# A change to a kernel

A Trainium2 kernel in Tile. Each change is traced through the code before it is run; then its result is given, and at the end why.

## The inputs

From the reference program:

~~~python
kernel_name = 'mk_hybrid_d1_jaxref_r8_bd9ab5'
~~~

The reference program's inputs, by name, type and shape:

~~~text
L0_attn_a_x: float32 [4, 1024, 256]
L0_attn_a_lora_start_indices: int32 [4]
L0_attn_a_Wq: float32 [256, 256]
L0_attn_a_Aq: float32 [4, 16, 256]
L0_attn_a_Bq: float32 [4, 256, 16]
L0_attn_a_Wk: float32 [256, 256]
L0_attn_a_Ak: float32 [4, 16, 256]
L0_attn_a_Bk: float32 [4, 256, 16]
L0_attn_a_Wv: float32 [256, 256]
L0_attn_a_Av: float32 [4, 16, 256]
L0_attn_a_Bv: float32 [4, 256, 16]
L0_attn_a_Wo: float32 [256, 256]
L0_attn_a_Ao: float32 [4, 16, 256]
L0_attn_a_Bo: float32 [4, 256, 16]
L0_attn_b_w_in: float32 [256, 1288]
L0_attn_b_conv_w: float32 [768, 4]
L0_attn_b_conv_b: float32 [768]
L0_attn_b_dt_bias: float32 [8]
L0_attn_b_A_log: float32 [8]
L0_attn_b_D: float32 [8]
L0_attn_b_norm_w: float32 [512]
L0_attn_b_w_out: float32 [512, 256]
L0_ffn_Wr: float32 [256, 4]
L0_ffn_br: float32 [4]
L0_ffn_Wg: float32 [4, 256, 1024]
L0_ffn_Wu: float32 [4, 256, 1024]
L0_ffn_Wd: float32 [4, 1024, 256]
~~~

## The kernel

This version passes the check below. Parts that the changes do not touch are left out, as marked.

~~~python
import math
from contextlib import ExitStack
from itertools import chain, count
import numpy as np
import concourse.bass as bass
import concourse.tile as tile
from concourse import mybir
from concourse._compat import with_exitstack
F32 = mybir.dt.float32
F32R = mybir.dt.float32r
I32 = mybir.dt.int32
AF = mybir.ActivationFunctionType
ALU = mybir.AluOpType
AX = mybir.AxisListType
P = 128
NB, SEQ, D = 4, 1024, 256
NBLK = SEQ // P
NH, DK = 16, 16
HG = NH // 4
NLORA, RANK = 4, 16
LR = NLORA * RANK
NE, DFF = 4, 1024
DIN, DST, DCONV, NMH, HD = 512, 128, 4, 8, 64
NCC = (DIN + 2 * DST) // P
EPS = 1e-5
MASKED = -1e30
TB = 512
NTOK = NB * SEQ
W_ROW = 2 * D + 2
FT = 256
NT = NTOK // FT + NE - 1
REG = NTOK + FT
OOB = 1 << 24
def bcast(ap, axis, n):
    a = ap.unsqueeze(axis)
    shape = list(a.shape)
    shape[axis] = n
    return a.to_broadcast(shape)
@with_exitstack
def hybrid_block(ctx: ExitStack, tc: tile.TileContext, t, out: bass.AP):
    nc = tc.nc
    keep = ctx.enter_context(tc.tile_pool(name="keep", bufs=1))
    psum_now = {}
    def psum_pool(name, two, one):
        pool = tc.tile_pool(name=name, bufs=1, space=bass.MemoryType.PSUM)
        psum_now.update(two=two, one=one)
        return pool
    def ps2(name):
        return psum_now["pool"].tile([P, 2, 512], F32, tag="two", name=name, bufs=psum_now["two"])
    def ps1(name):
        return psum_now["pool"].tile([P, 512], F32, tag="one", name=name, bufs=psum_now["one"])
    mats = keep.tile([P, 2, P], F32, tag="mats", name="mats")
    nc.sync.dma_start(mats, t["mats"].rearrange("m p c -> p m c"))
    ident, tri = mats[:, 0, :], mats[:, 1, :]
    ones = keep.tile([P, P], F32, tag="ones", name="ones")
    nc.vector.memset(ones, 1.0)
    wr = keep.tile([P, 2, NE], F32, tag="wr", name="wr")
    br = keep.tile([P, NE], F32, tag="br", name="br")
    nc.gpsimd.dma_start(wr, t["Wr"].rearrange("(k p) e -> p k e", p=P))
    nc.gpsimd.dma_start(br, t["br"].partition_broadcast(P))
    def counted(shape, pattern, name, base=0, by_partition=0):
        i = keep.tile([P, *shape], I32, tag=f"{name}_i", name=f"{name}_i")
        nc.gpsimd.iota(i, pattern=pattern, base=base, channel_multiplier=by_partition)
        f = keep.tile([P, *shape], F32, tag=name, name=name)
        nc.vector.tensor_copy(f, i)
        return f
# ... lines 67 to 71 left out
    token_no = keep.tile([P, NTOK // P], I32, tag="token_no", name="token_no")
    nc.gpsimd.iota(token_no, pattern=[[P, NTOK // P]], base=0, channel_multiplier=1)
    goes_on = keep.tile([P, NE, 4], F32, tag="goes_on", name="goes_on")
    nc.vector.memset(goes_on, 1.0)
    nc.vector.memset(goes_on[:, :, 0:1], 0.0)
    def evacuate(n, dst, src):
        if n % 2:
            nc.scalar.copy(dst, src)
        else:
            nc.vector.tensor_copy(dst, src)
    def rsqrt(v, name):
        n = v.shape[1]
        bits = keep.tile([P, n], I32, tag=f"rs_bits{n}", name=f"rs_bits_{name}", bufs=2)
        y = bits.bitcast(F32)
        u = keep.tile([P, n], F32, tag=f"rs_u{n}", name=f"rs_u_{name}", bufs=2)
        nc.vector.tensor_single_scalar(bits, v.bitcast(I32), 1, op=ALU.logical_shift_right)
        nc.vector.tensor_scalar(bits, bits, -1.0, float(0x5F3759DF), op0=ALU.mult, op1=ALU.add)
        for i in range(3):
            nc.vector.tensor_tensor(u, y, y, ALU.mult)
            nc.vector.scalar_tensor_tensor(u, u, -0.5, v, op0=ALU.mult, op1=ALU.mult)
            nc.vector.scalar_tensor_tensor(v if i == 2 else y, u, 1.5, y, op0=ALU.add, op1=ALU.mult)
    def silu2(dst, src, t):
        nc.scalar.activation(t, src, AF.Tanh, scale=0.5)
        nc.vector.scalar_tensor_tensor(dst, t, 1.0, src, op0=ALU.add, op1=ALU.mult)
    def layernorm(pool, xs, xln, name):
        n = xs.shape[1]
        stats = pool.tile([P, n, 6], F32, tag="ln_stats", name=f"stats_{name}", bufs=2)
        mv = pool.tile([P, n, 2], F32, tag="ln_mv", name=f"mv_{name}", bufs=2)
        rstd = pool.tile([P, n], F32, tag="ln_rstd", name=f"rstd_{name}", bufs=2)
# ... lines 101 to 105 left out
        shift = pool.tile([P, n], F32, tag="ln_shift", name=f"shift_{name}", bufs=2)
# ... lines 107 to 111 left out
    def transposed(xln, dst, name):
        for k in range(2):
            pt = ps1(f"xT_{name}_{k}")
            for i in range(4):
                nc.tensor.transpose(pt[:, i * P : (i + 1) * P], xln[:, i, k * P : (k + 1) * P], ident)
            evacuate(k, dst[:, k, :], pt)
    sorted_rows = tc.dram_tile([NE * REG, W_ROW], F32, name="sorted_rows")
    x_mid = tc.dram_tile([NTOK, D], F32, name="x_mid")
    blank = keep.tile([P, W_ROW // 2], F32, tag="blank", name="blank")
    nc.vector.memset(blank, 0.0)
    def fill():
        for r in range(0, NE * REG, 1024):
            nc.sync.dma_start(
                sorted_rows[r : r + 1024, :].rearrange("(p i) (h w) -> p (i h) w", p=P, h=2), bcast(blank, 1, 16)
            )
            yield
    def apart(write):
        tc.declare_no_dep(write.ins, group=counts["group"], reason="rows of its own")
        tc.add_to_no_dep_group(counts["group"], write.ins)
        counts["writes"].append(write.ins.name)
    def after_writes(gather):
        for written in counts["writes"]:
            tc.add_manual_dep(
                gather.ins,
                written,
                mybir.DependencyInfo(mybir.DependencyClass.Sync, mybir.DependencyReason.DATA),
                reason="its rows",
            )
    def small(shape, tag, name, dtype=F32, bufs=2):
        return keep.tile([P, *shape], dtype, tag=tag, name=f"{tag}_{name}", bufs=bufs)
    def new_rows(name):
        return rows_from["pool"].tile([P, 4, W_ROW], F32, tag="rows", name=f"rows_{name}", bufs=rows_from["bufs"])
    rows_from = {}
    counts = {}
    def reset_counts(name):
        counts.update(group=f"rows_{name}", writes=[])
        for what, tag in (("now", "count"), ("done", "done")):
            counts[what] = small([NE], tag, name)
            nc.vector.memset(counts[what], 0.0)
    def send(rows, tok0, name):
        for _ in send_parts(rows, tok0, name):
            pass
    def send_parts(rows, tok0, name):
        xln = rows[:, :, 0:D]
# ... lines 156 to 188 left out
        before, now = counts["now"], small([NE], "count", name)
# ... lines 190 to 209 left out
        slot = small([4], "slot", name)
        nc.vector.tensor_reduce(slot, place, axis=AX.X, op=ALU.add)
        slot_i = small([4], "slot_i", name, I32)
        nc.vector.tensor_copy(slot_i, slot)
        for i in range(4):
            apart(
                nc.gpsimd.indirect_dma_start(
                    out=sorted_rows,
                    out_offset=bass.IndirectOffsetOnAxis(ap=slot_i[:, i : i + 1], axis=0),
                    in_=rows[:, i, :],
                    in_offset=None,
                )
            )
    def tile_table(name, n_tiles, last):
        cnt, done = counts["now"], counts["done"]
        n_i = small([NE], "n_i", name, I32)
        n_t = small([NE], "n_t", name)
        nc.vector.tensor_single_scalar(n_t, cnt, float(FT - 1 if last else 0), op=ALU.add)
        nc.vector.tensor_copy(n_i, n_t)
        nc.vector.tensor_single_scalar(n_i, n_i, FT.bit_length() - 1, op=ALU.logical_shift_right)
        nc.vector.tensor_copy(n_t, n_i)
        nc.vector.tensor_tensor(n_t, n_t, done, ALU.subtract)
        end = small([NE], "end", name)
        nc.vector.tensor_tensor_scan(end, ones[:, 0:NE], n_t, 0.0, op0=ALU.mult, op1=ALU.add)
        first = small([NE], "first", name)
        nc.vector.tensor_tensor(first, end, n_t, ALU.subtract)
        def table(tag):
            return small([NT, NE], tag, name, bufs=1)[:, 0:n_tiles, :]
        tiles = bcast(tile_no[:, 0:n_tiles], 2, NE)
        is_in, j, part = table("is_in"), table("j"), table("part")
        nc.vector.tensor_tensor(is_in, tiles, bcast(end, 1, n_tiles), ALU.is_lt)
        nc.vector.tensor_tensor(j, tiles, bcast(first, 1, n_tiles), ALU.subtract)
        nc.vector.tensor_single_scalar(part, j, 0.0, op=ALU.is_ge)
        nc.vector.tensor_tensor(is_in, is_in, part, ALU.mult)
        nc.vector.tensor_tensor(j, j, bcast(done, 1, n_tiles), ALU.add)
        nc.vector.tensor_single_scalar(j, j, float(FT), op=ALU.mult)
        def summed(value, tag):
            r = small([NT], tag, name)[:, 0:n_tiles]
            nc.vector.tensor_tensor(part, value, is_in, ALU.mult)
            nc.vector.tensor_reduce(r, part, axis=AX.X, op=ALU.add)
            return r
        expert = summed(bcast(which, 1, n_tiles), "expert")
        left = table("left")
        nc.vector.tensor_tensor(left, bcast(cnt, 1, n_tiles), j, ALU.subtract)
        limit = summed(left, "limit")
        nc.vector.tensor_tensor(left, j, bcast(region, 1, n_tiles), ALU.add)
        nc.vector.tensor_single_scalar(left, left, 1.0, op=ALU.add)
        row = summed(left, "row")
        steer = small([2, NT], "steer", name, I32)
        nc.vector.tensor_copy(steer[:, 0, 0:n_tiles], expert)
        nc.vector.tensor_copy(steer[:, 1, 0:n_tiles], row)
        over = small([NT, FT // P], "over", name, bufs=1)[:, 0:n_tiles, :]
        nc.vector.tensor_tensor(over, in_tile[:, 0:n_tiles, :], bcast(limit, 2, FT // P), ALU.is_ge)
        nc.vector.tensor_single_scalar(over, over, float(OOB), op=ALU.mult)
        over_i = small([NT, FT // P], "over_i", name, I32)
        nc.vector.tensor_copy(over_i[:, 0:n_tiles, :], over)
        if not last:
            taken, now = small([NE], "taken", name), small([NE], "done", name)
            nc.vector.tensor_scalar(taken, first, -1.0, float(n_tiles), op0=ALU.mult, op1=ALU.add)
            nc.vector.tensor_single_scalar(taken, taken, 0.0, op=ALU.max)
            nc.vector.tensor_tensor(taken, taken, n_t, ALU.min)
            nc.vector.tensor_tensor(now, done, taken, ALU.add)
            counts["done"] = now
            return steer, None, over_i
        slots = small([NT, FT // P], "slots", name, bufs=1)[:, 0:n_tiles, :]
        slots_i = small([NT, FT // P], "slots_i", name, I32, bufs=1)
        nc.vector.tensor_tensor(slots, in_tile[:, 0:n_tiles, :], bcast(row, 2, FT // P), ALU.add)
        nc.vector.tensor_tensor(slots_i[:, 0:n_tiles, :], slots, over, ALU.add)
        left_i = small([1], "left_i", name, I32)
        nc.vector.tensor_copy(left_i, end[:, NE - 1 :])
        counts["left"] = left_i
        return steer, slots_i, over_i
    pf = ctx.enter_context(tc.tile_pool(name="ffn", bufs=1))
    ffn_bufs = dict(t_rows=2, t_xT=2, t_h=4, t_to=2)
    w_places, w_taken = [(pf, 3)] * 3, count()
    def ffn_tile(n, table, dst, name):
        steer, slots, over = table
        def mine(shape, tag, name, dtype=F32):
            return pf.tile([P, *shape], dtype, tag=tag, name=f"{tag}_{name}", bufs=ffn_bufs[tag])
        def weight(shape, which):
            pool, bufs = w_places[next(w_taken) % len(w_places)]
            return pool.tile([P, *shape], F32, tag="t_w", name=f"t_{which}_{name}", bufs=bufs)
        rows = mine([FT // P, W_ROW], "t_rows", name)
        e = nc.sync.value_load(steer[0:1, 0, n : n + 1], min_val=0, max_val=NE - 1)
        if slots is None:
            row = nc.sync.value_load(steer[0:1, 1, n : n + 1], min_val=0, max_val=NE * REG - FT)
            after_writes(nc.sync.dma_start(rows, sorted_rows[bass.ds(row, FT), :].rearrange("(i p) w -> p i w", p=P)))
        else:
            nc.gpsimd.memset(rows, 0.0)
            for i in range(FT // P):
                after_writes(
                    nc.gpsimd.indirect_dma_start(
                        out=rows[:, i, :],
                        out_offset=None,
                        in_=sorted_rows,
                        in_offset=bass.IndirectOffsetOnAxis(ap=slots[:, n, i : i + 1], axis=0),
                        bounds_check=NE * REG - 1,
                        oob_is_err=False,
                    )
                )
        w = {}
        for which in ("Wg", "Wu"):
            w[which] = weight([2, DFF], which)
            nc.sync.dma_start(
                w[which], t[which].rearrange("e d f -> (e d) f")[bass.ds(e * D, D), :].rearrange("(k p) f -> p k f", p=P)
            )
        yield
        pt = ps1(f"xT_{name}").rearrange("p (k i c) -> p k i c", k=2, i=2)
        for i in range(FT // P):
            for k in range(2):
                nc.tensor.transpose(pt[:, k, i, :], rows[:, i, k * P : (k + 1) * P], ident)
        xT = mine([2, FT], "t_xT", name)
        nc.vector.tensor_copy(xT.rearrange("p k (i c) -> p k i c", i=2), pt)
        yield
        wd = weight([DFF // P, D], "Wd")
        nc.sync.dma_start(
            wd, t["Wd"].rearrange("e f d -> (e f) d")[bass.ds(e * DFF, DFF), :].rearrange("(f p) d -> p f d", p=P)
        )
        hs = []
        for q in range(DFF // P // 2):
            gu = ps2(f"gu_{name}_{q}").rearrange("p f (w c) -> p f w c", w=2)
            for i in range(2):
                f = 2 * q + i
                for j, which in enumerate(("Wg", "Wu")):
                    for k in range(2):
                        nc.tensor.matmul(
                            gu[:, i, j, :], w[which][:, k, f * P : (f + 1) * P], xT[:, k, :], start=(k == 0), stop=(k == 1)
                        )
            h = mine([2, FT], "t_h", f"{name}_{q}")
            silu2(h, gu[:, :, 0, :], h)
            nc.vector.scalar_tensor_tensor(h, h, 0.5, gu[:, :, 1, :], op0=ALU.mult, op1=ALU.mult)
            hs.append(h)
            yield
        xo = rows[:, :, D : 2 * D]
        to = mine([FT // P], "t_to", name, I32)
        nc.gpsimd.tensor_tensor(to, rows[:, :, 2 * D + 1].bitcast(I32), over[:, n, :], ALU.add)
        for i in range(FT // P):
            y = ps1(f"y_{name}_{i}")[:, 0:D]
            for f in range(DFF // P):
                nc.tensor.matmul(
                    y,
                    hs[f // 2][:, f % 2, i * P : (i + 1) * P],
                    wd[:, f, :],
                    start=(f == 0),
                    stop=(f == DFF // P - 1),
                )
            nc.vector.scalar_tensor_tensor(
                xo[:, i, :], y, rows[:, i, 2 * D : 2 * D + 1], xo[:, i, :], op0=ALU.mult, op1=ALU.add
            )
            nc.gpsimd.indirect_dma_start(
                out=dst,
                out_offset=bass.IndirectOffsetOnAxis(ap=to[:, i : i + 1], axis=0),
                in_=xo[:, i, :],
                in_offset=None,
                bounds_check=NTOK - 1,
                oob_is_err=False,
            )
            yield
    def full_tiles(n):
        return max(0, -(-(n - NE * (FT - 1)) // FT))
    def one_by_one(n_tiles, dst, name):
        table = tile_table(name, n_tiles, last=False)
        tiles = [ffn_tile(n, table, dst, f"{name}_{n}") for n in range(n_tiles)]
        if tiles:
            next(tiles[0])
            yield
            yield
            yield
        for now, after in zip(tiles, [*tiles[1:], iter(())]):
            for q in range(1 + DFF // P // 2):
                next(now)
                if q == DFF // P // 2:
                    next(after, None)
                yield
            for _ in range(FT // P):
                next(now)
                yield
    def ffn_some(n_tiles, dst, name):
        yield from in_turn(n_tiles, tile_table(name, n_tiles, last=False), dst, name)
    def in_turn(n_tiles, table, dst, name):
        yield from in_turn_of([ffn_tile(n, table, dst, f"{name}_{n}") for n in range(n_tiles)], iter(()))
    def in_turn_of(tiles, last):
        next(tiles[0])
        yield
        next(tiles[0])
        for now, after in zip(tiles, [*tiles[1:], last]):
            for q in range(DFF // P // 2):
                yield
                next(now)
                if q == 0:
                    next(after, None)
            if after is not last:
                next(after)
            for _ in range(FT // P):
                yield
                next(now)
    def ffn_rest(n_tiles, dst, name):
        table = tile_table(name, n_tiles, last=True)
        n_sure = n_tiles - (NE - 1)
        tiles = [ffn_tile(n, table, dst, f"{name}_{n}") for n in range(n_tiles)]
        yield from in_turn_of(tiles[: n_sure], tiles[n_sure])
        engines = [mybir.EngineType.PE, mybir.EngineType.Activation, mybir.EngineType.DVE, mybir.EngineType.Pool, mybir.EngineType.SP]
        left = nc.values_load(counts["left"][0:1, 0:1], engines=engines, min_val=0, max_val=NT)
        for n in range(n_sure, n_tiles):
            with tc.If(left > n):
                for _ in tiles[n]:
                    pass
            if n + 1 < n_tiles:
                next(tiles[n + 1])
    def attention(pa):
        def loaded(shape, tag, src, engine, dtype=F32):
            w = pa.tile(shape, dtype, tag=tag, name=tag)
            engine.dma_start(w, src)
            return w
        starts_i = loaded([LR, NLORA], "starts_i", t["starts"].partition_broadcast(LR), nc.scalar, I32)
        owner = loaded([LR, 1], "owner", t["owner"], nc.scalar)
        bt_qkv = loaded([LR, HG, 3, 64], "bt_qkv", t["b_qkv"], nc.scalar)
        a_qkv = loaded([LR, 3, D], "a_qkv", t["a_qkv"], nc.scalar)
        rope = amats = bt_o = a_o = wo = None
        def load_more():
            nonlocal rope, amats, bt_o, a_o, wo
            rope = loaded([P, NBLK, 2, DK], "rope", t["rope"].rearrange("(n p) w e -> p n w e", p=P), nc.sync)
            amats = loaded([P, P], "amats", t["amats"][0], nc.sync)
            bt_o = loaded([LR, D], "bt_o", t["b_o"], nc.sync)
            a_o = loaded([LR, D], "a_o", t["a_o"], nc.sync)
            wo = loaded([P, 2, D], "wo", t["w_o"].rearrange("(k p) o -> p k o", p=P), nc.sync)
        starts = pa.tile([LR, NLORA], F32, tag="starts", name="starts")
        nc.vector.tensor_copy(starts, starts_i)
        below = pa.tile([LR, NB, NLORA], F32, tag="below", name="below")
        for b in range(NB):
            nc.vector.tensor_single_scalar(below[:, b, :], starts, float(b), op=ALU.is_le)
        ids = pa.tile([LR, NB], F32, tag="ids", name="ids")
        nc.vector.tensor_reduce(ids, below, axis=AX.X, op=ALU.add)
        nc.vector.tensor_scalar(ids, ids, -1.0, 0.0, op0=ALU.add, op1=ALU.max)
        msk = pa.tile([LR, NB], F32, tag="msk", name="msk")
        nc.vector.tensor_scalar(msk, ids, owner[:, 0:1], None, op0=ALU.is_equal)
        sels = []
        for p in range(2):
            w = pa.tile([P, P], F32, tag="sel", name=f"sel_{p}", bufs=2)
            nc.gpsimd.memset(w, 0.0)
            for a in range(2):
                nc.gpsimd.memset(w[64 * a + 32 * p : 64 * a + 32 * p + 2, :], 1.0)
            r = pa.tile([P, P], F32R, tag="sel_r", name=f"sel_r_{p}", bufs=2)
            nc.vector.tensor_copy(r, w)
            sels.append(r)
        vs = []
        for i in range(3):
            v = pa.tile([P, NBLK, 3 * (DK + 1) + 32], F32, tag=f"v{i}", name=f"v{i}")
            nc.gpsimd.memset(v, 0.0)
            nc.vector.memset(v[:, :, DK : 4 * (DK + 1) : DK + 1], 1.0)
            vs.append(v)
        mm = pa.tile([P, 4, P], F32, tag="mm", name="mm")
        nc.gpsimd.memset(mm, 0.0)
        dens = tc.dram_tile([NB * HG * 2, 4 * 512], F32, name="dens")
        def merge(b, weff):
            btm = pa.tile([LR, HG, 3, 64], F32, tag="btm", name=f"btm_{b}")
            nc.vector.tensor_scalar_mul(btm, bt_qkv, msk[:, b : b + 1])
            for k in range(2):
                pm = ps2(f"merge_{b}_{k}")
                for h in range(2):
                    for w in range(3):
                        nc.tensor.matmul(
                            pm[:, h, 0:384].rearrange("p (c w e) -> p c w e", c=2, w=3)[:, :, w, :],
                            a_qkv[:, w, k * P : (k + 1) * P],
                            btm[:, 2 * h : 2 * h + 2, w, :],
                            start=True,
                            stop=True,
                        )
                nc.vector.tensor_tensor(
                    weff[:, k, :].rearrange("p (h o) -> p h o", h=2),
                    pm[:, :, 0:384],
                    weff[:, k, :].rearrange("p (h o) -> p h o", h=2),
                    ALU.add,
                )
            return weff
        def merge_o(b):
            btmo = pa.tile([LR, D], F32, tag="btmo", name=f"btmo_{b}")
            nc.vector.tensor_scalar_mul(btmo, bt_o, msk[:, b : b + 1])
            weffo = pa.tile([P, 2, D], F32, tag="weffo", name=f"weffo_{b}")
            pm = ps1(f"mergeo_{b}").rearrange("p (k o) -> p k o", k=2)
            for k in range(2):
                nc.tensor.matmul(pm[:, k, :], a_o[:, k * P : (k + 1) * P], btmo, start=True, stop=True)
            nc.vector.tensor_tensor(weffo, pm, wo, ALU.add)
            return weffo
        class Batch:
            pass
        batches = {}
        def begin(b):
            B = batches[b] = Batch()
            B.xT = pa.tile([P, 2, SEQ], F32, tag="xT", name=f"xT_{b}")
            B.o = [pa.tile([P, SEQ], F32, tag="o", name=f"o_{b}_{k}", bufs=3) for k in range(2)]
            for g in range(2):
                other = b == 0 and g == 1
                xln = pa.tile([P, 4, D], F32, tag="pe" if other else "x", name=f"x_{b}_{g}", bufs=4 if other else 1)
                nc.sync.dma_start(xln, t["x"][b, g * TB : (g + 1) * TB].rearrange("(n p) d -> p n d", p=P))
                if g == 0:
                    weff = pa.tile([P, 2, HG * 192], F32, tag="weff", name=f"weff_{b}")
                    nc.sync.dma_start(weff, t["w_qkv"].rearrange("(k p) o -> p k o", p=P))
                if b == 0:
                    yield
                layernorm(pa, xln, xln, f"a{b}_{g}")
                if g == 0:
                    B.weff = merge(b, weff)
                yield
                transposed(xln, B.xT[:, :, g * 512 : (g + 1) * 512], f"a{b}_{g}")
                yield
        def finish(b, g):
            B = batches[b]
            rows = new_rows(f"a{b}_{g}")
            nc.sync.dma_start(
                rows[:, :, D : 2 * D], t["x"][b, g * TB : (g + 1) * TB].rearrange("(n p) d -> p n d", p=P)
            )
            if g == 0:
                B.weffo = merge_o(b)
            yield
            for bp in range(2):
                po = ps1(f"po_{b}_{g}_{bp}").rearrange("p (n o) -> p n o", n=2)
                for i in range(2):
                    tok = slice((4 * g + 2 * bp + i) * P, (4 * g + 2 * bp + i + 1) * P)
                    for k in range(2):
                        nc.tensor.matmul(po[:, i, :], B.o[k][:, tok], B.weffo[:, k, :], start=(k == 0), stop=(k == 1))
                xs = rows[:, 2 * bp : 2 * bp + 2, D : 2 * D]
                nc.vector.tensor_tensor(xs, po, xs, ALU.add)
            yield
            yield from send_parts(rows, b * SEQ + g * TB, f"a{b}_{g}")
            yield
        def one_of_two(name):
            return ps2(name)[:, 0, :]
        one_now = one_of_two
        class Heads:
            def __init__(self, n):
                self.n, self.b, self.c = n, n // HG, n % HG
                self.name = f"{self.b}_{self.c}"
                self.v = vs[n % 3]
                self.q, self.k, self.mneg, self.qtok, self.ktok = {}, {}, {}, {}, {}
                self.mx = None
            def project(self, bp, by=nc.gpsimd):
                B, name = batches[self.b], f"{self.name}_{bp}"
                blks = slice(2 * bp, 2 * bp + 2)
                pp = one_now(f"qkv_{name}").rearrange("p (n o) -> p n o", n=2)
                for i in range(2):
                    tok = slice((2 * bp + i) * P, (2 * bp + i + 1) * P)
                    for k in range(2):
                        nc.tensor.matmul(
                            pp[:, i, 0:192],
                            B.xT[:, k, tok],
                            B.weff[:, k, self.c * 192 : (self.c + 1) * 192],
                            start=(k == 0),
                            stop=(k == 1),
                        )
                nc.scalar.copy(
                    self.v[:, blks, 0 : 4 * (DK + 1)].rearrange("p n (j e) -> p n j e", j=4)[:, :, :, 0:DK],
                    pp[:, :, 128:192].rearrange("p n (j e) -> p n j e", j=4),
                )
                qk = pa.tile([P, 2, 8, DK], F32, tag="qk", name=f"qk_{name}", bufs=2)
                nc.scalar.copy(qk.rearrange("p n j e -> p n (j e)"), pp[:, :, 0:128])
                t1 = pa.tile([P, 2, 8, DK], F32, tag="rope1", name=f"rope1_{name}", bufs=2)
                t2 = pa.tile([P, 2, 8, DK], F32, tag="rope2", name=f"rope2_{name}")
                by.tensor_tensor(t1, qk, bcast(rope[:, blks, 0, :], 2, 8), ALU.mult)
                qkp = qk.rearrange("p n j (e w) -> p n j e w", w=2)
                t2p = t2.rearrange("p n j (e w) -> p n j e w", w=2)
                sinp = rope[:, blks, 1, :].rearrange("p n (e w) -> p n e w", w=2)
                for w in range(2):
                    by.tensor_tensor(
                        t2p[:, :, :, :, w], qkp[:, :, :, :, 1 - w], bcast(sinp[:, :, :, w], 2, 8), ALU.mult
                    )
                by.tensor_tensor(t1, t1, t2, ALU.add)
                tok = {}
                for which, (tag, his, los) in enumerate((("qtok", (0, 3), (1, 2)), ("ktok", (0, 2), (1, 3)))):
                    w = pa.tile([P, 2, 4, 4, DK], F32, tag=tag, name=f"{tag}_{name}", bufs=2 + 2 * which)
                    r = t1[:, :, 4 * which : 4 * which + 4, :]
                    for n in range(2):
                        wn = w[:, :, :, his[0] : his[1] + 1 : his[1] - his[0], :]
                        nc.scalar.copy(wn[:, n].bitcast(F32R), bcast(r[:, n], 2, 2))
                    for n in range(2):
                        wn = w[:, :, :, los[0] : los[1] + 1 : los[1] - los[0], :]
                        by.tensor_tensor(wn[:, n], bcast(r[:, n], 2, 2), bcast(w[:, n, :, 0, :], 2, 2), ALU.subtract)
                    tok[tag] = w
                self.qtok[bp], self.ktok[bp] = tok["qtok"], tok["ktok"]
            def turn(self, half, which, p):
                src, dst = ((self.qtok, self.q), (self.ktok, self.k))[which]
                pt = one_now(f"turn_{self.name}_{half}_{which}_{p}")
                for i in range(4):
                    nc.tensor.transpose(
                        pt[:, i * P : (i + 1) * P],
                        src[2 * half + i // 2][:, i % 2, 2 * p : 2 * p + 2].rearrange("p j w e -> p (j w e)"),
                        ident,
                    )
                tag = "qk"[which] + "s"
                dst[p, half] = pa.tile([P, 512], F32R, tag=tag, name=f"{tag}_{self.name}_{half}_{p}", bufs=8)
                nc.scalar.copy(dst[p, half], pt)
            def piece(self, u):
                if u in (2, 3, 6, 7):
                    self.project(u % 4 - 2 + u // 6 * 2)
                elif u in (4, 5):
                    self.turn(0, 0, u - 4)
                elif u in (8, 9):
                    self.turn(0, 1, u - 8)
                elif u in (12, 13):
                    for p in range(2):
                        self.turn(1, u - 12, p)
            def maxima(self, qb, h):
                if self.mx is None:
                    self.mx = pa.tile([P, NBLK, 4, 2], F32, tag="mx", name=f"mx_{self.name}", bufs=2)
                keys = (qb + 1) * P
                w = min(512, keys - 512 * h)
                for p in range(2):
                    sc = ps2(f"s1_{self.name}_{qb}_{h}_{p}")
                    for a in range(2):
# ... lines 619 to 629 left out
            def negated(self, qt):
                neg = pa.tile([P, 4, 4], F32, tag="neg", name=f"neg_{self.name}_{qt}", bufs=2)
# ... lines 632 to 644 left out
                self.mneg[qt] = pa.tile([P, 512], F32R, tag="mneg", name=f"mneg_{self.name}_{qt}", bufs=3)
                nc.vector.tensor_copy(self.mneg[qt], pt)
            def exps(self, qt, kc):
                off = max(0, kc * P - qt * 512)
                pes = []
                for p in range(2):
# ... lines 651 to 661 left out
                    pe = pa.tile([P, 2, 512], F32, tag="pe", name=f"pe_{self.name}_{qt}_{kc}_{p}", bufs=4)
# ... lines 663 to 670 left out
            def weigh(self, qt, kc, off, pes):
                nkc = 4 * (qt + 1)
                if kc == 0:
                    self.acc = psum_now["pool"].tile([P, 512], F32, tag="acc", name=f"acc_{self.name}_{qt}", bufs=1)
# ... lines 675 to 684 left out
            def divide(self, qt):
                B, name, n = batches[self.b], f"{self.name}_{qt}", 2 * self.n + qt
                cols = slice(qt * 512, (qt + 1) * 512)
                raw = pa.tile([P, 512], F32, tag="raw", name=f"raw_{name}")
                nc.vector.tensor_copy(raw, self.acc)
                den = pa.tile([P, DK], F32, tag="den", name=f"den_{name}", bufs=2)
# ... lines 691 to 701 left out
                if self.c % 2 == 0:
                    B.inv = getattr(B, "inv", {})
                    B.inv[qt] = pa.tile([P, 512], F32, tag="inv", name=f"inv_{name}", bufs=2)
# ... lines 705 to 715 left out
        def look(H, u):
            qb, h = first_pass[u]
            H.maxima(qb, h)
            if (qb, h) == (3, 0):
                H.negated(0)
            if u == len(first_pass) - 1:
                H.negated(1)
        first = begin(0)
        next(first)
        load_more()
        next(first)
        next(first)
        next(first)
        H, after = heads[0], heads[1]
        H.project(0)
        H.project(1, nc.vector)
        for _ in first:
            pass
        for which in range(2):
            for p in range(2):
# ... lines 736 to 754 left out
        late = None
        starting, sending, tiles, n_done = iter(()), iter(()), fill(), 0
        def stage(n_halves):
            nonlocal n_done
            n_tiles = full_tiles(n_halves * TB) - n_done
            n_done += n_tiles
            return one_by_one(n_tiles, x_mid, f"f1_{n_halves}")
        for n, H in enumerate(heads):
            after = heads[n + 1] if n + 1 < len(heads) else None
            then = heads[n + 2] if n + 2 < len(heads) else None
            for u, (qt, kc) in enumerate(second_pass):
# ... lines 766 to 779 left out
                if H.c == 1 and H.b + 1 < NB and u == 8:
                    starting = begin(H.b + 1)
                next(starting, None)
                next(sending, None)
                if u not in (2, 3, 6, 7):
                    next(tiles, None)
                if H.c == 0 and n and u == 9:
                    for _ in tiles:
                        pass
                    tiles = stage(2 * H.b)
        late[0].weigh(*late[1:])
        for _ in sending:
            pass
        sending = finish(NB - 1, 1)
        next(sending)
        for _ in tiles:
            pass
        last = stage(2 * NB - 1)
        next(last)
        for n_pieces in (3, 1, 2, 1, 1):
            next(sending)
            for _ in range(n_pieces):
                next(last)
        for _ in chain(sending, last):
            pass
        return n_done
    reset_counts("f1")
    rows_from.update(bufs=1)
    with tc.tile_pool(name="attn", bufs=1) as pa, psum_pool("psum_a", 3, 1) as psum_now["pool"]:
# ... lines 809 to 811 left out
    more_w = ctx.enter_context(tc.tile_pool(name="ffn_w", bufs=1))
    w_places += [(more_w, 2)] * 2
    rest = ffn_rest(NT - n_done, x_mid, "f1")
    next(rest)
    pb = ctx.enter_context(tc.tile_pool(name="phase_b", bufs=1))
    rows_from.update(pool=pb, bufs=1)
    def work(name, tag, bufs):
        return pb.tile([P, 512], F32, tag=tag, name=name, bufs=bufs)
    w_in = pb.tile([P, 2, 2 * DIN + 2 * DST + NMH], F32, tag="w_in", name="w_in")
    nc.sync.dma_start(w_in, t["w_in"].rearrange("(k p) o -> p k o", p=P))
    w_out = pb.tile([P, DIN // P, D], F32, tag="w_out", name="w_out")
    nc.sync.dma_start(w_out, t["w_out"].rearrange("(k p) o -> p k o", p=P))
    norm_w = pb.tile([P, DIN // P], F32, tag="norm_w", name="norm_w")
    conv_w = pb.tile([P, NCC, DCONV], F32, tag="conv_w", name="conv_w")
    conv_b = pb.tile([P, NCC], F32, tag="conv_b", name="conv_b")
    heads = pb.tile([P, 3, NMH], F32, tag="heads", name="heads")
# ... lines 828 to 836 left out
    a_of = pb.tile([P, 2, NMH], F32, tag="a_of", name="a_of")
# ... lines 838 to 841 left out
    own_h = pb.tile([P, NMH], F32, tag="own_h", name="own_h")
    own_n = pb.tile([P, 4], F32, tag="own_n", name="own_n")
# ... lines 844 to 847 left out
    by_l = pb.tile([P, NMH, P], F32R, tag="by_l", name="by_l")
    by_s = pb.tile([P, 4, P], F32R, tag="by_s", name="by_s")
    nc.vector.tensor_copy(by_l[64:P], bcast(own_h[64:P], 2, P))
    nc.vector.tensor_copy(by_s[0:64], bcast(own_n[0:64], 2, P))
    ident_r = pb.tile([P, P], F32R, tag="ident_r", name="ident_r")
    nc.vector.tensor_copy(ident_r, ident)
    later = pb.tile([P, P], F32, tag="gm", name="later", bufs=2)
    nc.sync.dma_start(later, t["amats"][1])
    later_r = pb.tile([P, 4, P], F32R, tag="later_r", name="later_r")
# ... lines 857 to 876 left out
    def per_head(w):
        return w.rearrange("p (h e) -> p h e", h=NMH)
    class Half:
        def __init__(self, b, g):
            self.b, self.g, self.name = b, g, f"m{b}_{g}"
            self.tok0 = b * SEQ + g * TB
            self.xc, self.zs, self.m, self.tok = [], [], {}, {}
        def load(self):
            name = self.name
            self.xs = pb.tile([P, 4, D], F32, tag="xs", name=f"xs_{name}", bufs=3)
            nc.sync.dma_start(self.xs, x_mid[self.tok0 : self.tok0 + TB, :].rearrange("(n p) d -> p n d", p=P))
            xln = pb.tile([P, 4, D], F32, tag="xln", name=f"xln_{name}")
            layernorm(pb, self.xs, xln, name)
            yield
            self.xT = pb.tile([P, 2, TB], F32, tag="xT_b", name=f"xT_{name}")
            transposed(xln, self.xT, name)
            nc.gpsimd.tensor_tensor(self.xs, self.xs, xln, ALU.add)
            yield
        def channels(self, cc):
            name = f"{self.name}_{cc}"
            if cc == 4 and self.g == 0:
                carries[self.b] = pb.tile([P, NCC, DCONV - 1], F32, tag="carry", name=f"carry_{self.b}", bufs=NB)
# ... lines 899 to 905 left out
            raw = pb.tile([P, DCONV - 1 + TB], F32, tag="xbc", name=f"raw_{name}", bufs=2)
# ... lines 907 to 921 left out
        def gate(self, i):
            pz = ps1(f"z_{self.name}_{i}")
            for k in range(2):
                nc.tensor.matmul(
                    pz, self.xT[:, k, i * P : (i + 1) * P], w_in[:, k, 0:DIN], start=(k == 0), stop=(k == 1)
                )
            z = work(f"z_{self.name}_{i}", "z", 8)
            silu2(z, pz, z)
            self.zs.append(z)
# ... lines 931 to 947 left out
        def sums(self):
            name, dt = self.name, self.dt
            a = pb.tile([P, 4, 4, NMH], F32, tag="a", name=f"a_{name}")
# ... lines 951 to 959 left out
            parts = pb.tile([P, P], F32, tag="parts", name=f"parts_{name}")
# ... lines 961 to 974 left out
        def front(self):
            yield from self.load()
            self.steps()
            yield
            for cc in (4, 5, 0, 1, 2, 3):
                self.channels(cc)
                yield
            for i in range(4):
                self.gate(i)
                yield
            self.sums()
            yield
        def decays(self, i):
# ... lines 988 to 995 left out
            m = pb.tile([P, NMH, P], F32, tag="m", name=f"m_{n}", bufs=2)
            nc.scalar.activation(m.rearrange("p (a h) l -> p a (h l)", a=2), pm, AF.Exp)
            gm = pb.tile([P, P], F32, tag="gm", name=f"gm_{n}", bufs=2)
# ... lines 999 to 1001 left out
        def tokens(self, i):
# ... lines 1003 to 1012 left out
            if self.goes_on(i):
# ... lines 1014 to 1017 left out
                bt = pb.tile([P, P], F32, tag="bt", name=f"bt_{n}", bufs=2)
# ... lines 1019 to 1021 left out
        def goes_on(self, i):
            return not (self.g == 1 and i == 3)
        def prepare(self, i):
            self.decays(i)
            self.tokens(i)
        def chunk(self, i):
# ... lines 1028 to 1037 left out
            if self.goes_on(i):
                pst = ps1(f"st_{n}")
                nc.tensor.matmul(pst, bt, xdr, start=True, stop=True)
                new = pb.tile([P, DIN], F32, tag="state", name=f"state_{n}", bufs=NB + 1)
# ... lines 1042 to 1074 left out
        def back(self):
            for i in range(4):
                self.project(i)
                yield
            yield from send_parts(self.rows, self.tok0, self.name)
            yield
        @property
        def B(self):
            return self.xc[0]
        @property
        def C(self):
            return self.xc[1]
    for _ in rest:
        pass
    reset_counts("f2")
    halves = [Half(b, g) for g in range(2) for b in range(NB)]
    for _ in halves[0].front():
        pass
    halves[0].prepare(0)
    plan = (
# ... lines 1095 to 1100 left out
    back = iter(())
    tiles, coming, n_done = iter(()), iter(()), 0
    for n, H in enumerate(halves):
        after = halves[n + 1] if n + 1 < len(halves) else None
        front = after.front() if after else iter(())
        for i in range(4):
            if i < 3:
                H.prepare(i + 1)
            for step in plan[i]:
                if step == i:
                    H.chunk(i)
                elif step == "s":
                    n_tiles = full_tiles(n * TB) - n_done
                    n_done += n_tiles
                    if n_tiles:
                        coming = ffn_some(n_tiles, y_out, f"f2_{n}")
                        next(coming)
                else:
                    next({"b": back, "f": front, "t": tiles}[step], None)
            if i == 3 and after:
                after.prepare(0)
        tiles, back = chain(tiles, coming), H.back()
        coming = iter(())
    for _ in range(8):
        next(back, None)
        next(tiles, None)
        next(tiles, None)
    for _ in tiles:
        pass
    for _ in ffn_rest(NT - n_done, y_out, "f2"):
        pass
def _constants():
    p = np.arange(P)
# ... lines 1134 to 1147 left out
def kernel(**inputs):
# ... lines 1149 to 1151 left out
    at, mb, ff = "L0_attn_a_", "L0_attn_b_", "L0_ffn_"
# ... lines 1153 to 1175 left out
    t = {
        k[3:]: nc.dram_tensor(k, v.shape, mybir.dt.from_np(v.dtype), kind="ExternalInput").ap()
        for k, v in arrays.items()
    }
    out = nc.dram_tensor("out_y", (NB, SEQ, D), F32, kind="ExternalOutput").ap()
# ... lines 1181 to 1185 left out
~~~

## The check

Each version is built for the chip and then run in the instruction-level simulator with its race detector on. The run must end, and the outputs must be finite and agree with the reference within bounds. A version can fail by a data race, a semaphore race, a deadlock, NaN or inf, wrong values, a read of memory that it has not written, or a refusal by the build. The simulator fills memory that was never written with NaN and refuses most reads of bytes that still belong to an earlier tile. Tile gives a tile its slot at its first write; tiles of one tag take their slots in the order in which the code first writes them, while other ready work may be reordered; a deadlock over slots is found when the kernel is built.

## Change 1, to the kernel above

~~~diff
--- before.py
+++ after.py
@@ -411,11 +411,15 @@
         engines = [mybir.EngineType.PE, mybir.EngineType.Activation, mybir.EngineType.DVE, mybir.EngineType.Pool, mybir.EngineType.SP]
         left = nc.values_load(counts["left"][0:1, 0:1], engines=engines, min_val=0, max_val=NT)
         for n in range(n_sure, n_tiles):
+            if n + 1 < n_tiles:
+                next(tiles[n + 1])
+            if name=='f1':
+                for _ in tiles[n]:
+                    pass
+                continue
             with tc.If(left > n):
                 for _ in tiles[n]:
                     pass
-            if n + 1 < n_tiles:
-                next(tiles[n + 1])
     def attention(pa):
         def loaded(shape, tag, src, engine, dtype=F32):
             w = pa.tile(shape, dtype, tag=tag, name=tag)
~~~

### Trace

1. The diff touches only the last loop of `ffn_rest`.
 - Hunk part a: `next(tiles[n + 1])` moves from after tile n's body to before it. It touches tag `t_rows` (bufs 2), tag `t_w` in pools `pf` (3) and `more_w` (2), the register `e`, and the order in which `w_taken` is drawn.
 - Hunk part b: for `name=='f1'` the body of tile n runs without `tc.If(left > n)`. The f2 call keeps its `tc.If`.

2. Sizes. NT = 4096/256 + 3 = 19. `full_tiles(3584)` = ceil((3584-1020)/256) = ceil(10.02) = 11. Both calls are therefore `ffn_rest(8, ...)`, with n_sure = 5, and the loop runs n = 5, 6, 7. `in_turn_of` gives tile 5 its first stage at tile 4, q == 0.

3. Is f1 still right when a tile past `left` runs? For such a tile `is_in` is 0 for every expert, so expert, limit and row are 0. `in_tile` is in a left-out part, but partial tiles already compare it with limit by `is_ge`. A row index from 0 upward is at or above 0, so `over` = OOB = 1<<24. The gather is bounds-checked and `nc.gpsimd.memset(rows, 0.0)` has written every row, so nothing unwritten is read. Zeros through transpose, Tanh and matmuls stay finite. `to` = 0 + OOB on int32, an exact integer add on GPSIMD by the Trainium skill's GPSIMD page. It exceeds NTOK-1, so the scatter drops it. Expert 0's weights are legal to load. The values are unchanged.

4. Does `left` without a user matter in f1? The `values_load` still runs on five engines with a written source, `left_i`. It has no consumer there and increments nothing else in the printed code.

5. `t_rows`, bufs 2. At n = 5, tile 6 takes the slot of tile 4, whose body is already emitted. At n = 6, tile 7 takes the slot of tile 5, emitted in full one trip earlier. At n = 7 nothing new is started. Two live tiles fit in two slots.

6. Register `e`: tile 5's `e` is now live while tile 6's is loaded, and is used later for its Wd DMA. That is two values on SP, each a separate `value_load`. Nothing printed overwrites the first.

7. `t_w` order. Each tile takes Wg and Wu at stage 1 and Wd at stage 3. New order from tile 5: 5g 5u 6g 6u 5d 7g 7u 6d 7d. The old order was 5g 5u 5d 6g 6u 6d 7g 7u 7d. Places are count % 5, with 0, 1, 2 in `pf` and 3, 4 in `more_w`.

8. f1 counts. The 11 earlier tiles draw 33, so the rest starts at 33 and tile 5's Wg is 48. 5g 48 more_w, 5u 49 more_w, 6g 50 pf, 6u 51 pf, 5d 52 pf, 7g 53 and 7u 54 more_w, 6d 55 pf, 7d 56 pf. At 6d, `pf` holds 6g, 6u and 5d; 5d ends with tile 5, so a slot frees. For 7d, 6g ends with tile 6's gate matmuls. Without an `If`, ready work may also be reordered, so f1 has no cycle.

9. f2 counts. f1 ends at 57 and eleven f2 tiles bring it to 90, so 5g is 105. 5g pf(0), 5u pf(1), 6g 107 pf(2), 6u 108 more_w, 5d 109 more_w, 7g 110 pf, 7u 111 pf, 6d 112 pf, 7d 113 more_w.

10. Walk the f2 slots. Before If(5), `pf` = {5g, 5u, 6g}; tile 4's Wg has gone. Inside If(5), 5d wants `more_w`, which holds 6u and the finished 4d, so it fits. Before If(6), 7g and 7u take the slots of 5g and 5u. Now `pf` = {6g, 7g, 7u}, all written outside the block. Inside If(6), `wd = weight(...)` needs a fourth `pf` slot.

11. Who can free it? 7g and 7u are read only in If(7), after If(6). 6g is read by the gate matmuls inside If(6), but the tile was written outside. An `If` is scheduled as one unit that does not interleave with instructions outside it. If the release of 6g belongs to the outer scope, it follows the whole of If(6), while If(6) cannot finish without 6d. That is a cycle.

12. Could the release fall inside the block? The gate matmuls do not read `wd`, so by data alone 6g could end at q = 3 and 6d follow. In the old order 6d's `pf` place was never blocked by its own tile: the places five back were 5g for 6d and 6g for 7d, which end with the previous tile. PSUM tiles are recycled inside the block, but they are also allocated there. The printed code gives no case of an outer tile freed inside an `If`. A release must hold on the untaken path too, which favours the outer scope.

13. Remaining: 7d at 113 wants `more_w`, holding 6u and 5d, both over by If(7). `t_h`, `t_xT` and `t_to` keep their order within a tile.

14. Weighing: f1 closes on values and slots. The decisive place is 6d in f2's If(6), where `pf` has three outer tiles live. The likely outcome is a slot deadlock found at build; a pass remains possible if releases occur inside the conditional block.

Verdict before the run: it deadlocks (chance of passing: 36 in 100).

### Result

The version deadlocked.

~~~text
DeadlockException: Deadlock detected!
Tile t_Wd_f2_6_19802 (needed by I-19794, BassTileConditionalBlock from kernel.py::420) is waiting for a slot of tag 't_w' of pool 'ffn' (bufs=3); all of that tag's slots are held by t_Wg_f2_6_19679, t_Wg_f2_7_19790, t_Wu_f2_7_19792.
If the tiles on a line above must be live at the same time, raise bufs= for their tag or give some of them another tag.
  line 1185, in kernel: with tile.TileContext(nc) as tc:
~~~

## Trying a fix

Steps 10 and 11 found this fault: t_Wd_f2_6_19802 is the 6d that block I-19794 needs, and t_Wg_f2_6_19679, t_Wg_f2_7_19790 and t_Wu_f2_7_19792 are 6g, 7g and 7u in the 3 slots of pool 'ffn'. The early `next(tiles[n + 1])` sets it off; 6d needs `more_w`.

~~~diff
--- before.py
+++ after.py
@@ -418,4 +418,6 @@
                     pass
                 continue
+            if n + 2 == n_tiles:
+                next(w_taken)
             with tc.If(left > n):
                 for _ in tiles[n]:
~~~

The skipped draw is 112, so 6d becomes 113, in `more_w`, which holds live 6u and finished 5d. Then 7d is 114, also in `more_w`, whose 6u and 6d are over by If(7). The f1 path leaves by `continue` and keeps its counts, and no space is added. The five live weights of If(6) just fit five slots. The remaining risk is a fault behind this one: registers live across blocks, or f1's unconditional tiles meeting a left-out line. Chance of passing: 80 in 100.

The patched version passed the check.

The run confirms that the one skipped draw is enough: the build finds an order and the outputs agree, though the patched version was not run on a chip. The patch cures the fault, since 6d now takes a place whose earlier tile is over. It keeps both parts of the change and gives up only the even rotation: `ffn` loses a turn. It rests on this draw count, so other sizes need a recount.

## Why change 1 failed

A tile first written inside a `tc.If` needs a slot that is free before the block. The rule comes from the block being scheduled as one unit, and the message bears it out: a last read inside the block does not free an outer tile's slot in time. Before the change 6d was draw 110 and 7g and 7u came after the block, so `ffn` held only tile 5's finished weights.

On a chip. The build stops while the instructions are being ordered, so no program exists and nothing reaches a chip.

The trace in hindsight. Steps 9, 10 and 11 decided it, and they hold: the draw count, the three outer tiles in `ffn` and the cycle. Step 12 weighed the reading in which the slot is freed inside the block, and the message settles that against it. Steps 3 and 8 are supported as well: the patched version runs the surplus `f1` tiles unconditionally in the same draw order, and it passes. Step 13's worry-free reading of 7d agrees with the pass, although 7d is draw 114 there and no longer 113.

To carry over. When a prefetch is moved ahead of a `tc.If` body, redraw the slot rotation by hand and count the slots held by tiles written outside the block and still to be read in it or after it. A tile first written inside it cannot rely on a slot whose outer tile is last read in that same block.
